# A change to a kernel

A Trainium2 kernel in Tile. Each change is traced through the code before it is run; then its result is given, and at the end why.

## The inputs

The reference program's inputs, by name, type and shape:

~~~text
x: float32 [625, 1024]
src: int32 [20000]
dst: int32 [20000]
edge_type_2: int32 [20000]
L0_gnn_ln_weight: float32 [1024]
L0_gnn_W_rel: float32 [2, 1024, 286]
L0_gnn_W_root: float32 [1024, 286]
L0_gnn_conv_bias: float32 [286]
L0_gnn_wo_weight: float32 [286, 1024]
L0_ffn_rW: float32 [1024, 8]
L0_ffn_rb: float32 [8]
L0_ffn_W1: float32 [8, 1024, 256]
L0_ffn_b1: float32 [8, 256]
L0_ffn_W2: float32 [8, 256, 1024]
L0_ffn_b2: float32 [8, 1024]
L0_ffn_sW1: float32 [2, 1024, 256]
L0_ffn_sb1: float32 [2, 256]
L0_ffn_sW2: float32 [2, 256, 1024]
L0_ffn_sb2: float32 [2, 1024]
~~~

## The kernel

This version passes the check below. Parts that the changes do not touch are left out, as marked.

~~~python
from contextlib import ExitStack
import concourse.bass as bass
import concourse.tile as tile
from concourse import mybir
from concourse._compat import with_exitstack
from concourse.masks import make_identity
F32 = mybir.dt.float32
F32R = mybir.dt.float32r
F16 = mybir.dt.float16
I32 = mybir.dt.int32
AF = mybir.ActivationFunctionType
ALU = mybir.AluOpType
AX = mybir.AxisListType
N = 625
NP = 626
D = 1024
E = 20000
R = 2
F = 286
FP = 288
H = 256
NE = 8
NS = 2
TP = 125
NT = N // TP
KD = D // 128
HK = H // 128
LN_EPS = 1e-5
T5_EPS = 1e-6
EP = 125
EC = E // EP
ER = EC // 2
SH = 313
SPLIT = 2048.0
ROUND = 1.5 * 2.0**23
CB = 8
NB = EC // CB
WIN = 63
BASE_STEP = 31
BASE_0 = -14
DVE_BLOCKS = ()
HN_POOL = ()
EARLY = 12
KEYS = R * N
DK = R * TP
RANKS = (1, 5, 2, 6, 3, 7, 4, 0)
CAPS = (2, 1, 2, 1, 2, 1, 2, 3)
CT0 = [sum(CAPS[:k]) for k in range(NE + 1)]
T0 = CT0[NE]
LATE = 128 * CT0[NE - 1]
XT = 5
NTILE = T0 + XT
UNITS = []
for _k in range(NE):
    for _a in range(0, CAPS[_k], 2):
        UNITS.append((_k, CT0[_k] + _a, min(2, CAPS[_k] - _a)))
FM = F - 256
ST = 96
def block_base(b):
    return BASE_STEP * b + BASE_0
@with_exitstack
def gnn_ffn_kernel(
    ctx: ExitStack,
    tc: tile.TileContext,
    x: bass.AP,
    src: bass.AP,
    dst: bass.AP,
    edge_type: bass.AP,
    ln_w: bass.AP,
    W_rel: bass.AP,
    W_root: bass.AP,
    conv_bias: bass.AP,
    wo: bass.AP,
    rW: bass.AP,
    rb: bass.AP,
    W1: bass.AP,
    b1: bass.AP,
    W2: bass.AP,
    b2: bass.AP,
    sW1: bass.AP,
    sb1: bass.AP,
    sW2: bass.AP,
    sb2: bass.AP,
    out: bass.AP,
):
    nc = tc.nc
    const = ctx.enter_context(tc.tile_pool(name="const", bufs=1))
    small = ctx.enter_context(tc.tile_pool(name="small", bufs=3))
    mem = ctx.enter_context(tc.tile_pool(name="mem", bufs=1))
    dram = ctx.enter_context(tc.tile_pool(name="dram", bufs=1, space=bass.MemoryType.DRAM))
    psum = ctx.enter_context(tc.tile_pool(name="psum", bufs=1, space=bass.MemoryType.PSUM))
    gnn = ExitStack()
    gmem = gnn.enter_context(tc.tile_pool(name="gmem", bufs=1))
    early = ExitStack()
    emem = early.enter_context(tc.tile_pool(name="emem", bufs=1))
    proj = ExitStack()
    pmem = proj.enter_context(tc.tile_pool(name="pmem", bufs=1, side="right"))
    def ps(tag, name):
        return psum.tile([128, 512], F32, tag=tag, name=name, bufs={"mm": 3, "ct": 3, "cb": 2}[tag])
    def column_pair(name):
        return [mem.tile([128, KD, NP], F32R, tag=f"col{i}", name=f"{name}{i}") for i in range(2)]
    def row_tile(shape, dtype, name):
        return mem.tile(shape, dtype, tag="row", name=name, bufs=5)
    def pair_tile(shape, dtype, name):
        return mem.tile(shape, dtype, tag="pair", name=name, bufs=2)
    def bcast_rows(v, parts):
        return bass.AP(tensor=v.tensor, offset=v.offset, ap=[[0, parts], [1, v.shape[0]]])
    def mm3(o, a, b, start, stop):
        nc.tensor.matmul(o, a[0], b[0], start=start, stop=False)
        nc.tensor.matmul(o, a[0], b[1], start=False, stop=False)
        nc.tensor.matmul(o, a[1], b[0], start=False, stop=stop)
    def low_part(lo, value, hi):
        nc.vector.tensor_tensor(lo, value, hi.bitcast(F32), op=ALU.subtract)
    xh = mem.tile([TP, NT, D], F32, name="xh")
    root = gmem.tile([TP, NT, 256 + ST], F32, name="root")
    lnw = root.rearrange("p t f -> p (t f)")[:, :D]
    wraw = {}
    def load_x(*tiles):
        for t in tiles:
            nc.sync.dma_start(xh[:, t, :], x[t * TP : (t + 1) * TP, :])
    def load_wg(r):
        v = (W_rel[r] if r < R else W_root).rearrange("(q k) f -> q k f", k=KD)
        if r < R:
            w = pair_tile([128, KD, F], F32, f"wgr_{r}")
            wraw[r] = [w[:, : KD // 2], w[:, KD // 2 :]]
        else:
            wraw[r] = [row_tile([128, KD // 2, F], F32, f"wgr_{r}_{i}") for i in range(2)]
        for i in range(2):
            nc.sync.dma_start(wraw[r][i], v[:, i * KD // 2 : (i + 1) * KD // 2])
    load_x(0)
    nc.scalar.dma_start(lnw, bcast_rows(ln_w, TP))
    load_x(1)
    load_wg(0)
    load_x(2, 3, 4)
    hns = {t: row_tile([TP, KD, 128], F32, f"hn_{t}") for t in range(3)}
    ei = row_tile([ER, 3, 2, EP], I32, "ei")
    for i, v in enumerate((dst, edge_type, src)):
        nc.sync.dma_start(ei[:, i], v.rearrange("(h r p) -> r h p", h=2, p=EP))
    load_wg(1)
    iota = const.tile([128, SH + 1], F16, name="iota")
    nc.gpsimd.iota(iota, pattern=[[1, SH + 1]], base=0, channel_multiplier=0,
                   allow_small_or_imprecise_dtypes=True)
    ident = const.tile([128, 128], F32, name="ident")
    make_identity(nc, ident)
    steps = const.tile([128, 2, 128], F16, name="steps")
    nc.vector.tensor_sub(steps[:, 1, :127], ident[:, 1:], ident[:, :127])
    nc.vector.tensor_scalar(steps[:, 0, :127], steps[:, 1, :127], 0.5, None, op0=ALU.mult)
    ones16 = const.tile([TP, 128], F16, name="ones16")
    nc.gpsimd.memset(ones16, 1.0)
    blk = const.tile([ER, 2], I32, name="blk")
    nc.gpsimd.iota(blk, pattern=[[ER, 2]], base=0, channel_multiplier=1)
    base2 = const.tile([ER, 2], F32, name="base2")
    nc.vector.tensor_scalar(blk, blk, 3, None, op0=ALU.arith_shift_right)
    nc.vector.tensor_scalar(base2, blk, 2.0 * BASE_STEP, 2.0 * BASE_0 - 0.5, op0=ALU.mult, op1=ALU.add)
    eT = emem.tile([EP, 3, EC], F32, name="eT")
    nkey, srcm, sval = eT[:, 0], eT[:, 1], eT[:, 2]
    def edges():
        ef = row_tile([ER, 3, 2, EP], F32, "ef")
        tmp = emem.tile([ER, 2, EP], F32, name="etmp")
        G = nc.gpsimd
        G.tensor_copy(ef[:, 1], ei[:, 1])
        G.tensor_scalar(tmp, ef[:, 1], -1.0, None, op0=ALU.add)
        G.tensor_mul(tmp, tmp, ef[:, 1])
        G.tensor_scalar(tmp, tmp, 0.5, 8192.0, op0=ALU.is_gt, op1=ALU.mult)
        G.tensor_add(tmp, tmp, ef[:, 1])
        G.tensor_scalar(ef[:, 0], ei[:, 0], 2.0, None, op0=ALU.mult)
        G.tensor_add(ef[:, 0], ef[:, 0], tmp)
        for h in range(2):
            G.tensor_scalar(ef[:, 0, h], ef[:, 0, h], -1.0, base2[:, h : h + 1], op0=ALU.mult, op1=ALU.add)
        G.tensor_scalar(tmp, ei[:, 2], SH - 0.5, None, op0=ALU.is_gt)
        G.tensor_scalar(ef[:, 2], tmp, SPLIT - 1.0, 1.0, op0=ALU.mult, op1=ALU.add)
        G.tensor_scalar(tmp, tmp, -float(SH), None, op0=ALU.mult)
        G.tensor_copy(ef[:, 1], ei[:, 2])
        G.tensor_add(ef[:, 1], ef[:, 1], tmp)
        return ef
    def edge_columns(ef):
        p = ps("mm", "p_edges")
        pv = p[:EP, : 3 * EC].rearrange("p (q h r) -> p q h r", q=3, h=2)
        for q in range(3):
            for h in range(2):
                nc.tensor.transpose(pv[:, q, h, :], ef[:, q, h, :], ident[:ER, :ER])
        nc.vector.tensor_copy(eT, p[:EP, : 3 * EC].rearrange("p (q c) -> p q c", q=3))
    ok = const.tile([TP, 1], F32, name="ok")
    n_far = const.tile([1, 1], I32, name="n_far")
    def outside():
        far = emem.tile([EP, EC + 1], F32, name="far")
        nc.vector.tensor_scalar(far[:, :EC], nkey, float(WIN), None, op0=ALU.add)
        nc.vector.tensor_mul(far[:, :EC], far[:, :EC], far[:, :EC])
        nc.vector.tensor_scalar(far[:, :EC], far[:, :EC], float(WIN) ** 2, None, op0=ALU.is_gt)
        nc.vector.tensor_reduce(far[:, EC:], far[:, :EC], axis=AX.X, op=ALU.add)
        far16 = emem.tile([EP, 1], F16, name="far16")
        nc.vector.tensor_copy(far16, far[:, EC:])
        p = ps("mm", "p_far")
        nc.tensor.matmul(p[:TP, :1], ones16[:, :TP], far16, start=True, stop=True)
        nc.vector.tensor_copy(n_far, p[:1, :1])
        nc.vector.tensor_scalar(ok, p[:TP, :1], 0.5, None, op0=ALU.is_lt)
    cb = emem.tile([TP, F], F32, name="cb")
    nc.scalar.dma_start(cb, bcast_rows(conv_bias, TP))
    rb_t = const.tile([TP, NE], F32, name="rb_t")
    nc.scalar.dma_start(rb_t, bcast_rows(rb, TP))
    rw_t = emem.tile([128, KD, NE], F32, name="rw_t")
    nc.scalar.dma_start(rw_t, rW.rearrange("(q k) e -> q k e", k=KD))
    NB1 = NS + NE
    vec = emem.tile([NB1, H], F32, name="vec")
    nc.scalar.dma_start(vec[:NS], sb1)
    nc.scalar.dma_start(vec[NS:], b1)
    def rsqrt(a, name):
        n = a.shape[-1]
        c = small.tile([TP, 3, 2 * NT], F32, tag="rsq", name=name)
        r, q, o = (c[:, i, :n] for i in range(3))
        nc.scalar.activation(r, a, AF.Ln)
        nc.scalar.activation(r, r, AF.Exp, scale=-0.5)
        nc.vector.tensor_mul(q, r, a)
        nc.vector.tensor_mul(q, q, r)
        nc.vector.tensor_scalar(q, q, -0.5, 1.5, op0=ALU.mult, op1=ALU.add)
        nc.vector.tensor_mul(o, r, q)
        return o
    def stats(row, mv, name):
        st = small.tile([TP, 2, 6], F32, tag="st", name=name + "s")
        for s in range(2):
            nc.vector.bn_stats(st[:, s, :], row[:, s * 512 : (s + 1) * 512])
        nc.vector.bn_aggr(mv, st.rearrange("p a b -> p (a b)"))
    def grouped(row):
        return row.rearrange("p (q k) -> p k q", k=KD)
    mvs = small.tile([TP, NT, 2], F32, name="mvs", bufs=1)
    rows = small.tile([TP, 3, NT], F32, name="rows", bufs=1)
    rstd, one, shift = (rows[:, i] for i in range(3))
    def measure(t):
        stats(xh[:, t, :], mvs[:, t], f"ln1_{t}")
    def center(t):
        if t not in hns:
            hns[t] = row_tile([TP, KD, 128], F32, f"hn_{t}")
        return nc.vector.scalar_tensor_tensor(hns[t], grouped(xh[:, t, :]), mvs[:, t, :1], grouped(lnw),
                                              op0=ALU.subtract, op1=ALU.mult).ins
    def scales(t0, t1):
        n, name = t1 - t0, f"ln1_{t0}"
        mean, var = mvs[:, t0:t1, 0], mvs[:, t0:t1, 1]
        a = small.tile([TP, 2 * NT], F32, tag="nrm", name=name + "a")
        nc.vector.tensor_scalar(a[:, :n], var, 1.0 + T5_EPS, T5_EPS * LN_EPS, op0=ALU.mult, op1=ALU.add)
        nc.vector.tensor_scalar(a[:, n : 2 * n], var, LN_EPS, None, op0=ALU.add)
        r = rsqrt(a[:, : 2 * n], name + "r")
        nc.vector.tensor_copy(rstd[:, t0:t1], r[:, :n])
        nc.vector.tensor_scalar(one[:, t0:t1], r[:, n : 2 * n], 1.0, None, op0=ALU.add)
        nc.vector.tensor_mul(shift[:, t0:t1], mean, r[:, n : 2 * n])
        nc.vector.tensor_scalar(shift[:, t0:t1], shift[:, t0:t1], -1.0, None, op0=ALU.mult)
    def to_columns(t, row, col, tags):
        for g in range(2):
            p = ps(tags[g], f"p_t{g}_{t}")
            pv = p[:, : 4 * TP].rearrange("p (k n) -> p k n", k=4)
            for k in range(4):
                nc.tensor.transpose(pv[:, k, :], row[:, 4 * g + k, :], ident[:TP, :TP])
            o = [c[:, 4 * g : 4 * g + 4, t * TP : (t + 1) * TP] for c in col]
            nc.scalar.copy(o[0], pv)
            low_part(o[1], pv, o[0])
    wg = {}
    def split_wg(r):
        hi = pmem.tile([128, KD, F], F32R, tag=f"wgh{r}", name=f"wgh_{r}")
        lo = pmem.tile([128, KD, F], F32R, tag=f"wgl{r}", name=f"wgl_{r}")
        for i in range(2):
            k = slice(i * KD // 2, (i + 1) * KD // 2)
            nc.scalar.copy(hi[:, k], wraw[r][i])
            low_part(lo[:, k], wraw[r][i], hi[:, k])
        wg[r] = (hi, lo)
    def project(m, r):
        p = ps("mm", f"p_proj_{m}_{r}")
        o = p[:TP, :F]
        rng = slice(m * TP, (m + 1) * TP)
        for k in range(KD):
            mm3(o, [c[:, k, rng] for c in nT], [c[:, k, :] for c in wg[r]], k == 0, k == KD - 1)
        scale = rstd[:, m : m + 1]
        if r < R:
            nc.scalar.activation(P[0][:, m, r, :F], o, AF.Copy, scale=scale)
            nc.vector.scalar_tensor_tensor(P[1][:, m, r, :F], o, scale, P[0][:, m, r, :F].bitcast(F32),
                                           op0=ALU.mult, op1=ALU.subtract)
        else:
            nc.scalar.activation(root[:, m, :F], o, AF.Copy, scale=scale)
            nc.gpsimd.tensor_add(root[:, m, :F], root[:, m, :F], cb)
    U = {}
    def count_block(b):
        p = ps("cb", f"p_cnt_{b}")
        for j in range(CB):
            c = b * CB + j
            oh_k = emem.tile([EP, 128], F16, tag="oh_k", name=f"ohk_{c}", bufs=8)
            if b in DVE_BLOCKS:
                nc.vector.tensor_scalar(oh_k, iota[:EP, :128], nkey[:, c : c + 1], 0.0, op0=ALU.add, op1=ALU.is_gt)
            else:
                nc.scalar.activation(oh_k, iota[:EP, :128], AF.Sign, bias=nkey[:, c : c + 1])
            oh_s = emem.tile([EP, SH + 1], F16, tag="oh_s", name=f"ohs_{c}", bufs=8)
            nc.vector.tensor_scalar(oh_s, iota[:EP, : SH + 1], srcm[:, c : c + 1], sval[:, c : c + 1],
                                    op0=ALU.is_equal, op1=ALU.mult)
            nc.tensor.matmul(p[:, : SH + 1], oh_k, oh_s, start=(j == 0), stop=(j == CB - 1))
        u = emem.tile([128, 2 * SH], F16, tag="U", name=f"U_{b}", bufs=5)
        t = emem.tile([128, SH], F32, tag="Ut", name=f"Ut_{b}", bufs=2)
        nc.scalar.activation(t, p[:, :SH], AF.Copy, scale=1.0 / SPLIT, bias=ROUND)
        nc.scalar.activation(u[:, SH:], t, AF.Copy, bias=-ROUND)
        last = nc.vector.scalar_tensor_tensor(u[:, :SH], u[:, SH:], -SPLIT, p[:, :SH], op0=ALU.mult, op1=ALU.add)
        U[b] = u
        return last.ins
    def block_keys(b):
        lo = R * block_base(b)
        return lo, lo + R * WIN
    CT = {}
    def blocks_of(d):
        return [b for b in range(NB) if block_keys(b)[0] < DK * (d + 1) and block_keys(b)[1] > DK * d]
    def source_major(d):
        pc = [ps("ct", f"p_ct_{d}_{i}") for i in range(3)]
        for n, b in enumerate(blocks_of(d)):
            k0, k1 = block_keys(b)
            a, z = max(k0, DK * d), min(k1, DK * (d + 1))
            for m in range(NT):
                at = 256 * (m % 2) + a - DK * d
                nc.tensor.matmul(pc[m // 2][:TP, at : at + z - a], U[b][:, m * TP : (m + 1) * TP],
                                 steps[:, int(b in DVE_BLOCKS), a - k0 : z - k0], start=(n == 0 and m % 2 == 0),
                                 stop=(b == blocks_of(d)[-1]), skip_group_check=True)
        ct = row_tile([TP, NT, R, TP], F32R, f"ct_{d}")
        for i in range(3):
            w = 2 if i < 2 else 1
            pv = pc[i][:TP].rearrange("p (m c) -> p m c", m=2)[:, :w, :DK].rearrange(
                "p m (n r) -> p m r n", r=R)
            nc.scalar.activation(ct[:, 2 * i : 2 * i + w], pv, AF.Copy, scale=ok)
        CT[d] = ct
    def means(d, r, p):
        o = root[:, d, :F]
        inv = small.tile([TP, 2], F32, tag="inv", name=f"inv_{d}_{r}")
        nc.vector.tensor_scalar(inv[:, 0:1], p[:TP, F : F + 1], 1.0, None, op0=ALU.max)
        nc.vector.reciprocal(inv[:, 1:2], inv[:, 0:1])
        nc.vector.scalar_tensor_tensor(o, p[:TP, :F], inv[:, 1:2], o, op0=ALU.mult, op1=ALU.add)
    def aggregate(d):
        for r in range(R):
            p = ps("mm", f"p_agg_{d}_{r}")
            for m in range(NT):
                for i in range(2):
                    nc.tensor.matmul(p[:TP, :FP], CT[d][:, m, r, :], P[i][:, m, r, :],
                                     start=(m == 0 and i == 0), stop=(m == NT - 1 and i == 1))
            means(d, r, p)
    def stack3(row, at, n, name):
        hi = small.tile([TP, 32], F32R, tag="hi3", name=name)
        v = row[:, at : at + n]
        nc.vector.tensor_copy(hi[:, :n], v)
        low = row[:, at + 64 : at + 64 + n]
        nc.vector.tensor_sub(low, v, hi[:, :n].bitcast(F32))
        nc.vector.tensor_copy(row[:, at : at + 64].rearrange("p (a b) -> p a b", a=2)[:, :, :n],
                              hi[:, :n].bitcast(F32)[:, None, :].to_broadcast([TP, 2, n]))
    def elu(d):
        z = root[:, d, :F]
        e = gmem.tile([TP, F], F32, tag="elu", name=f"elu_{d}", bufs=2)
        nc.vector.tensor_scalar(e, z, 0.0, None, op0=ALU.min)
        nc.scalar.activation(e, e, AF.Exp)
        nc.vector.scalar_tensor_tensor(z, e, -1.0, z, op0=ALU.add, op1=ALU.max)
        stack3(root[:, d, :], 256, FM + 1, f"elhi_{d}")
    def general():
        cols = [mem.tile([128, KD * NP], F32, tag=f"col{i}", name=f"gen{i}") for i in range(2)]
        C32 = [cols[0][:TP, m * KEYS : (m + 1) * KEYS] for m in range(NT - 1)] + [cols[1][:TP, :KEYS]]
        P32 = cols[1][:TP, KEYS : KEYS + NT * R * FP].rearrange("p (m r f) -> p m r f", m=NT, r=R)
        aux = pmem.tile([TP, 2 * EC], F32, tag="wgh0", name="gen_aux")
        srcf, gkey = aux[:, :EC], aux[:, EC:]
        giota = pmem.tile([TP, KEYS], F16, tag="wgh1", name="giota")
        step = 418
        goh = pmem.tile([EP, 2, N + 1 + step], F16, tag="wgh2", name="goh")
        nc.gpsimd.iota(giota, pattern=[[1, KEYS]], base=0, channel_multiplier=0,
                       allow_small_or_imprecise_dtypes=True)
        nc.vector.tensor_scalar(srcf, sval, 1.5, float(SH), op0=ALU.is_gt, op1=ALU.mult)
        nc.vector.tensor_add(srcf, srcf, srcm)
        for b in range(NB):
            cs = slice(b * CB, (b + 1) * CB)
            nc.vector.tensor_scalar(gkey[:, cs], nkey[:, cs], -1.0, float(R * block_base(b)) - 0.5,
                                    op0=ALU.mult, op1=ALU.add)
        nc.vector.tensor_tensor(P32, P[0].bitcast(F32), P[1].bitcast(F32), op=ALU.add)
        for c0 in range(0, KEYS, step):
            cn = min(step, KEYS - c0)
            accs = [ps("ct", f"g_{c0}_{m}") if m < 3 else ps("cb", f"g_{c0}_{m}") for m in range(NT)]
            for c in range(EC):
                oh_s, oh_k = goh[:, c % 2, :N], goh[:, c % 2, N + 1 :]
                nc.vector.tensor_scalar(oh_s, giota[:EP, :N], srcf[:, c : c + 1], None, op0=ALU.is_equal)
                nc.vector.tensor_scalar(oh_k[:, :cn], giota[:EP, c0 : c0 + cn], gkey[:, c : c + 1], None,
                                        op0=ALU.is_equal)
                for m in range(NT):
                    nc.tensor.matmul(accs[m][:TP, :cn], oh_s[:, m * TP : (m + 1) * TP], oh_k[:, :cn],
                                     start=(c == 0), stop=(c == EC - 1))
            for m in range(NT):
                nc.vector.tensor_copy(C32[m][:, c0 : c0 + cn], accs[m][:TP, :cn])
        for d in range(NT):
            for r in range(R):
                p = ps("mm", f"g_agg_{d}_{r}")
                for m in range(NT):
                    lhs = C32[m][:, d * DK : (d + 1) * DK].rearrange("p (n r) -> p r n", r=R)[:, r, :]
                    nc.tensor.matmul(p[:TP, :FP], lhs, P32[:, m, r, :], start=(m == 0), stop=(m == NT - 1))
                means(d, r, p)
    bT = const.tile([128, HK, NB1], F32, name="bT")
    def transpose_b1():
        p = ps("mm", "p_vec")
        for t in range(HK):
            nc.tensor.transpose(p[:, t * NB1 : (t + 1) * NB1], vec[:, t * 128 : (t + 1) * 128],
                                ident[:NB1, :NB1])
        nc.vector.tensor_copy(bT, p[:, : HK * NB1].rearrange("p (t e) -> p t e", t=HK))
    ysc = dram.tile([NTILE * 128, D], F32, name="ysc")
    def fill_further():
        at, end = T0 * 128, NTILE * 128
        while at < end:
            n = min(N, end - at)
            nc.sync.dma_start(ysc[at : at + n, :], x[:n, :])
            at += n
    rws = const.tile([128, KD, 2 * NE], F32R, name="rws")
    def split_router():
        nc.vector.tensor_copy(rws[:, :, :NE], rw_t)
        low_part(rws[:, :, NE:], rw_t, rws[:, :, :NE])
    nc.scalar.preload_act_table_set("natural_log_exp_and_others")
    nT = column_pair("nT")
    def columns_of_norm(t):
        centered = center(t)
        to_columns(t, hns[t], nT, ("ct", "ct"))
        return centered
    P = {}
    def place_projections():
        for i in range(2):
            P[i] = pair_tile([TP, NT, R, FP], F32R, f"P{i}")
        nc.gpsimd.memset(P[0][:, :, :, F:].bitcast(F32), 0.0)
        nc.gpsimd.memset(P[0][:, :, :, F : F + 1].bitcast(F32), 1.0)
        nc.gpsimd.memset(P[1][:, :, :, F:].bitcast(F32), 0.0)
    ready = [blocks_of(d)[-1] for d in range(NT)]
    units = [(m, r) for r in range(R + 1) for m in range(NT)]
    def next_projections(n):
        for _ in range(n):
            if units:
                project(*units.pop(0))
    place_projections()
    measure(0)
    centered = columns_of_norm(0)
    measure(1)
    scales(0, 2)
    columns_of_norm(1)
    with tc.issue_after(centered):
        split_wg(0)
    ef = edges()
    next_projections(1)
    for t in range(2, NT):
        measure(t)
    scales(2, NT)
    for t in range(2, NT):
        columns_of_norm(t)
        next_projections(1)
    split_router()
    next_projections(1)
    load_wg(2)
    split_wg(1)
    edge_columns(ef)
    nc.gpsimd.memset(root[:, :, F:], 0.0)
    nc.vector.tensor_copy(root[:, :, F], shift)
    blocks = list(range(NB))
    def next_block():
        b = blocks.pop(0)
        count_block(b)
        if b in ready:
            source_major(ready.index(b))
    for n in range(EARLY):
        if n == 1:
            outside()
            transpose_b1()
        if n == 2:
            split_wg(2)
        next_projections(-(-len(units) // (EARLY - n)))
        next_block()
    far_reg = nc.values_load(n_far[:1, :1], min_val=0, max_val=E)
    with tc.If(far_reg > 0):
        general()
    proj.close()
    ws = ctx.enter_context(tc.tile_pool(name="ws", bufs=1, side="right"))
    wsp = [ctx.enter_context(tc.tile_pool(name="wsp0", bufs=1, side="right"))]
    raws, pairs, splits = [], {}, [0]
    def raw_tile(name):
        return ws.tile([128, 2 * D], F32, tag="raw", name=name, bufs=3)
    w1_of = lambda v: v.rearrange("p (k t q) -> p k t q", k=KD, t=HK)
    w2_of = lambda v: v.rearrange("p (t d) -> p t d", t=HK)
    def split(raw, name, shape):
        i = splits[0] % 3
        splits[0] += 1
        v = wsp[min(i, 1)].tile([128, 2, 2 * D], F32R, tag=f"split{i}", name=name)
        for c in (slice(0, D), slice(D, 2 * D)):
            nc.scalar.copy(v[:, 0, c], raw[:, c])
            low_part(v[:, 1, c], raw[:, c], v[:, 0, c])
        return shape(v[:, 0]), shape(v[:, 1])
    wor = raw_tile("wor")
    nc.sync.dma_start(wor.rearrange("p (t m) -> p t m", t=2), wo[:256].rearrange("(t p) m -> p t m", p=128))
    wos = row_tile([ST, D], F32, "wos")
    for g in range(3):
        nc.gpsimd.memset(wos[32 * g : 32 * g + 32], 0.0 if g == 1 else 1.0)
        nc.sync.dma_start(wos[32 * g : 32 * g + FM], wo[256:])
    def load_static(w, name):
        raw = raw_tile(name)
        if "w1" in name:
            nc.sync.dma_start(raw, w.rearrange("(p k) h -> p (k h)", p=128))
        else:
            nc.sync.dma_start(w2_of(raw), w.rearrange("(t p) d -> p t d", p=128))
        raws.append((raw, name))
    load_static(sW1[0], "s1w1")
    wo_hi, wo_lo = split(wor, "wo", w2_of)
    wo_st = gmem.tile([ST, D], F32R, name="wo_st")
    nc.scalar.copy(wo_st, wos)
    low_part(wo_st[32:64], wos[32:64], wo_st[32:64])
    load_static(sW1[1], "s2w1")
    load_static(sW2[0], "s1w2")
    def split_next():
        raw, name = raws.pop(0)
        pairs[name] = split(raw, name, w1_of if "w1" in name else w2_of)
    eTs = {}
    def columns_of_elu(d):
        p = ps("ct", f"p_elT_{d}")
        pv = p[:, : 3 * TP].rearrange("p (k n) -> p k n", k=3)
        for k in range(3):
            n = 128 if k < 2 else ST
            nc.tensor.transpose(pv[:n, k, :], root[:, d, 128 * k : 128 * k + n], ident[:TP, :TP])
        hi = gmem.tile([128, 3, TP], F32R, tag="eTh", name=f"eTh_{d}", bufs=2)
        lo = gmem.tile([128, 2, TP], F32R, tag="eTl", name=f"eTl_{d}", bufs=2)
        nc.scalar.copy(hi[:, :2], pv[:, :2])
        nc.scalar.copy(hi[:ST, 2], pv[:ST, 2])
        low_part(lo, pv[:, :2], hi[:, :2])
        eTs[d] = (hi, lo)
    h2s = {}
    h2d = dram.tile([N, D], F32, name="h2d")
    def output_proj(d):
        hi, lo = eTs[d]
        for s in range(2):
            cols = slice(s * 512, (s + 1) * 512)
            p = ps("mm", f"p_y_{d}_{s}")
            for k in range(2):
                mm3(p[:TP, :], [hi[:, k, :], lo[:, k, :]], [wo_hi[:, k, cols], wo_lo[:, k, cols]], k == 0, False)
            nc.tensor.matmul(p[:TP, :], hi[:ST, 2, :], wo_st[:, cols], start=False, stop=True)
            nc.vector.scalar_tensor_tensor(xh[:, d, cols], xh[:, d, cols], one[:, d : d + 1], p[:TP, :],
                                           op0=ALU.mult, op1=ALU.add)
        mv = small.tile([TP, 2], F32, tag="mv2", name=f"mv2_{d}")
        stats(xh[:, d, :], mv, f"ln2_{d}")
        mean, var = mv[:, :1], mv[:, 1:]
        a = small.tile([TP, 1], F32, tag="va", name=f"va_{d}")
        nc.vector.tensor_scalar(a, var, LN_EPS, None, op0=ALU.add)
        rstd = rsqrt(a, f"ln2_{d}r")
        nb = small.tile([TP, 1], F32, tag="nb2", name=f"nb2_{d}")
        nc.vector.scalar_tensor_tensor(nb, mean, -1.0, rstd, op0=ALU.mult, op1=ALU.mult)
        h2 = row_tile([TP, KD, 128], F32, f"h2_{d}")
        nc.scalar.activation(h2, grouped(xh[:, d, :]), AF.Identity, scale=rstd, bias=nb)
        nc.sync.dma_start(h2d[d * TP : (d + 1) * TP, :], h2.rearrange("p k q -> p (k q)"))
        h2s[d] = h2
    h2T = column_pair("h2T")
    for c in h2T:
        nc.gpsimd.memset(c[:, :, N:].bitcast(F32), 0.0)
    gates = const.tile([TP, NT, NE], F32, name="gates")
    def gate(d0, d1):
        n = (d1 - d0) * TP + (d1 - d0) % 2
        p = ps("ct", f"p_gate_{d0}")
        for k in range(KD):
            for i in range(2):
                nc.tensor.matmul(p[: 2 * NE, :n], rws[:, k, :], h2T[i][:, k, d0 * TP : d0 * TP + n],
                                 start=(k == 0 and i == 0), stop=(k == KD - 1 and i == 1))
        g = gmem.tile([2 * NE, 2 * TP], F32, tag="gT", name=f"gT_{d0}")
        nc.scalar.copy(g[:, :n], p[: 2 * NE, :n])
        p = ps("ct", f"p_gateT_{d0}")
        for d in range(d0, d1):
            o = p[:TP, (d - d0) * 2 * NE : (d - d0 + 1) * 2 * NE]
            nc.tensor.transpose(o, g[:, (d - d0) * TP : (d - d0 + 1) * TP], ident[: 2 * NE, : 2 * NE])
        for d in range(d0, d1):
            o = p[:TP, (d - d0) * 2 * NE : (d - d0 + 1) * 2 * NE]
            nc.vector.tensor_add(gates[:, d], o[:, :NE], rb_t)
            nc.vector.tensor_add(gates[:, d], gates[:, d], o[:, NE:])
            order_gates(d)
        n = d1 - d0
        top = small.tile([TP, 2], F32, tag="top", name=f"top_{d0}")[:, :n]
        nc.vector.tensor_reduce(top, gates[:, d0:d1], axis=AX.X, op=ALU.max)
        nc.vector.tensor_sub(ex[:, d0:d1], gates[:, d0:d1], top[:, :, None].to_broadcast([TP, n, NE]))
        return nc.scalar.activation(ex[:, d0:d1], ex[:, d0:d1], AF.Exp).ins
    lower = const.tile([128, NE, NE], F32, name="lower")
    nc.gpsimd.iota(lower, pattern=[[1, NE], [-1, NE]], base=0, channel_multiplier=0,
                   allow_small_or_imprecise_dtypes=True)
    nc.vector.tensor_scalar(lower, lower, 0.0, None, op0=ALU.is_gt)
    order = const.tile([TP, NT, NE], F32, name="order")
    ex = const.tile([TP, NT, NE], F32, name="ex")
    sel16 = const.tile([TP, NT, NE], F16, name="sel16")
    def order_gates(d):
        full = [TP, NE, NE]
        t = gmem.tile([TP, 2, NE, NE], F32, tag="order", name=f"order_{d}")
        other = gates[:, d, None, :].to_broadcast(full)
        own = gates[:, d, :, None].to_broadcast(full)
        nc.vector.tensor_tensor(t[:, 0], other, own, op=ALU.is_equal)
        nc.vector.tensor_tensor(t[:, 1], other, own, op=ALU.is_gt)
        nc.vector.tensor_mul(t[:, 0], t[:, 0], lower[:TP])
        nc.vector.tensor_add(t[:, 1], t[:, 1], t[:, 0])
        nc.vector.tensor_reduce(order[:, d], t[:, 1], axis=AX.X, op=ALU.add)
        nc.vector.tensor_scalar(sel16[:, d], order[:, d], 1.5, None, op0=ALU.is_lt)
    for s in range(NT + 2):
        if s < NT:
            while len(CT) <= s:
                next_block()
            aggregate(s)
            elu(s)
        if 0 < s <= NT:
            columns_of_elu(s - 1)
            output_proj(s - 1)
        if blocks:
            next_block()
        if not blocks and len(wsp) == 1:
            early.close()
            wsp.append(ctx.enter_context(tc.tile_pool(name="wsp1", bufs=1, side="right")))
        if len(wsp) > 1 and splits[0] < 3:
            split_next()
        if 1 < s:
            to_columns(s - 2, h2s[s - 2], h2T, ("ct", "ct"))
        if s in (3, 5, 6):
            softened = gate(s - 3 if s < 6 else 4, s - 1)
    gnn.close()
    ffn = ctx.enter_context(tc.tile_pool(name="ffn", bufs=1))
    def fi(shape, name):
        return ffn.tile(shape, F32, name=name)
    def counted(name, pattern, mult=0, base=0, parts=128):
        t = ffn.tile([parts] + [n for _, n in pattern], F32, name=name)
        nc.gpsimd.iota(t, pattern=pattern, base=base, channel_multiplier=mult,
                       allow_small_or_imprecise_dtypes=True)
        return t
    FULL = [128, NE, NE]
    erow = counted("erow", [[1, NE]])
    pcol = counted("pcol", [[128, HK]], mult=1)
    tok = counted("tok", [[TP, NT]], mult=1, base=1)
    tri = ffn.tile([TP, TP], F16, name="tri")
    tri32 = ffn.tile([TP, TP], F32, tag="hf", name="tri32", bufs=2)
    nc.gpsimd.iota(tri32, pattern=[[1, TP]], base=0, channel_multiplier=-1, allow_small_or_imprecise_dtypes=True)
    nc.vector.tensor_scalar(tri, tri32, 0.0, None, op0=ALU.is_gt)
    table = fi([128, 3, NE], "table")
    capc = fi([128, NE], "capc")
    rrow = fi([128, NE], "rrow")
    for k in range(NE):
        nc.gpsimd.memset(rrow[:, k : k + 1], float(RANKS[k]))
        nc.gpsimd.memset(table[:, 0, k : k + 1], 128.0 * CAPS[k])
        nc.gpsimd.memset(table[:, 1, k : k + 1], 128.0 * CT0[k])
        nc.gpsimd.memset(capc[:, k : k + 1], (63.5 - 128.0 * CAPS[k]) / 128.0)
    slots = fi([TP, 2, NT], "slots")
    w2c = fi([TP, 2, NT], "w2c")
    sidx = ffn.tile([TP, 4, NT], I32, name="sidx")
    wch = fi([TP, 4, NT], "wch")
    tidx = ffn.tile([128, NTILE], I32, name="tidx")
    widx = ffn.tile([128, 1 + HK, NE], I32, name="widx")
    xwidx = ffn.tile([128, 1 + HK, XT], I32, name="xwidx")
    n_x = ffn.tile([128, 1], I32, name="n_x")
    bk = fi([128, NE, HK], "bk")
    bx = fi([128, XT, HK], "bx")
    wst = {}
    def rows_of(idx, expert):
        nc.vector.tensor_scalar(idx[:, 0], expert, 128.0, pcol[:, :1], op0=ALU.mult, op1=ALU.add)
        for t in range(HK):
            nc.vector.tensor_scalar(idx[:, 1 + t], expert, float(H), pcol[:, t : t + 1], op0=ALU.mult, op1=ALU.add)
    def route():
        V = nc.vector
        t_a = ffn.tile([128, 1024], F32, tag="y", name="t_a", bufs=2)
        t_c = ffn.tile([128, 512], F32, tag="hT", name="t_c", bufs=2)
        def part(t, at, shape):
            n = 1
            for m in shape[1:]:
                n *= m
            v = t[: shape[0], at : at + n]
            names = "abcd"[: len(shape) - 1]
            return v.rearrange(f"p ({' '.join(names)}) -> p {' '.join(names)}",
                               **{c: m for c, m in zip(names, shape[1:])})
        wide = [TP, NT, NE]
# ... lines 660 to 702 left out
        slot = fi(wide, "slot")
# ... lines 704 to 721 left out
        at = ffn.tile([TP, 2, NT, 128], F16, tag="hT", name="at", bufs=2)
        tile_of = part(t_c, 128, [TP, 2, NT, NTILE])
        tile16 = ffn.tile([TP, 2, NT, NTILE], F16, name="tile16")
# ... lines 725 to 740 left out
        V.reciprocal(tot[:, 1], tot[:, 0])
        w = row_tile([TP, NT, ST], F32, "w")
        nc.gpsimd.memset(w, 0.0)
        V.memset(w[:, :, :NS], 1.0)
# ... lines 745 to 762 left out
        tiles = erow[:, :XT, None].to_broadcast(xs)
# ... lines 764 to 773 left out
    def order_picks():
        V = nc.vector
# ... lines 776 to 789 left out
    def output_biases():
        v = pair_tile([ST, D + NP], F32R, "bias")
        b2x, wT = v[:, :D], v[:, D : D + N]
        nc.scalar.copy(b2x, b2r)
        low_part(b2x[32:64], b2r[32:64], b2x[32:64])
        for a, b in ((0, 3), (3, NT)):
            p = ps("mm", f"p_wT_{a}")
            for d in range(a, b):
                nc.tensor.transpose(p[:ST, (d - a) * TP : (d - a + 1) * TP], wst[0][:, d, :], ident[:TP, :TP])
            nc.vector.tensor_copy(wT[:, a * TP : b * TP], p[:ST, : (b - a) * TP])
        return b2x, wT
    W1v = W1.rearrange("e (p k) h -> (e p) (k h)", p=128)
    W2v = W2.rearrange("e h d -> (e h) d")
    def gather(o, table, idx):
        nc.gpsimd.indirect_dma_start(out=o, out_offset=None, in_=table,
                                     in_offset=bass.IndirectOffsetOnAxis(ap=idx, axis=0))
    def gather_w1(raw, idx, k):
        gather(raw, W1v, idx[:, 0, k : k + 1])
    def gather_w2(raw, idx, k):
        for t in range(HK):
            gather(raw[:, t * D : (t + 1) * D], W2v, idx[:, 1 + t, k : k + 1])
    def load_ranked(k, j):
        name = f"w{j + 1}_{k}"
        raw = raw_tile(name)
        (gather_w2 if j else gather_w1)(raw, widx, k)
        raws.append((raw, name))
    CUTS = ((0, 314), (314, NP))
    def hidden_tile(name):
        return ffn.tile([128, 314], F32, tag="hf", name=name, bufs=2)
    def shared_in(i, cut):
        w1 = pairs[f"s{i + 1}w1"]
        a, z = CUTS[cut]
        for t in range(HK):
            p = ps("mm", f"p_h_{i}_{t}_{a}")
            for k in range(KD):
                mm3(p[:, : z - a], [c[:, k, t, :] for c in w1], [c[:, k, a:z] for c in h2T], k == 0, k == KD - 1)
            hf = hidden_tile(f"hs_{i}_{t}_{a}")
            with tc.issue_after(softened):
                nc.scalar.activation(hf[:, : z - a], p[:, : z - a], AF.Gelu, bias=bT[:, t, i : i + 1])
            nc.vector.tensor_copy(shs[i][:, 0, t, a:z], hf[:, : z - a])
            low_part(shs[i][:, 1, t, a:z], hf[:, : z - a], shs[i][:, 0, t, a:z])
    xgs, xgTs, hTs = {}, {}, {}
    def fetch(u):
        _, t0, n = UNITS[u]
        xgs[u] = []
        for i in range(n):
            xg = row_tile([128, D], F32, f"xg_{u}_{i}")
            gather(xg, h2d, tidx[:, t0 + i : t0 + i + 1])
            xgs[u].append(xg)
    def turn(u, tiles):
        c = mem.tile([128, 2 * KD * 256], F32R, tag=f"col{turns[0] % 2}", name=f"xgT_{u}")
# ... lines 841 to 845 left out
        for i, xg in enumerate(tiles):
            for g in range(2):
# ... lines 848 to 853 left out
                low_part(o[1], pv, o[0])
        return xgT
    turns = [0]
    def hidden(u, w1, xgT, n, bias):
        hT = ffn.tile([128, 2, HK, 256], F32R, tag="hT", name=f"hT_{u}", bufs=2)
        for t in range(HK):
# ... lines 860 to 876 left out
            low_part(hT[:, 1, t, :n], hf, hT[:, 0, t, :n])
        return hT
    def results(u, w2, hT, t0, n):
        for i in range(n):
            y = ffn.tile([128, D], F32, tag="y", name=f"y_{u}_{i}", bufs=2)
            rng = slice(i * 128, (i + 1) * 128)
            for s in range(2):
                cols = slice(s * 512, (s + 1) * 512)
                p = ps("ct", f"p_o_{u}_{i}_{s}")
                for k in range(HK):
                    mm3(p, [hT[:, j, k, rng] for j in range(2)], [c[:, k, cols] for c in w2], k == 0, k == HK - 1)
                nc.scalar.copy(y[:, cols], p)
            at = (t0 + i) * 128
            nc.sync.dma_start(ysc[at : at + 128, :], y)
    def first_layer(u):
        k, _, n = UNITS[u]
        hTs[u] = hidden(u, pairs[f"w1_{k}"], xgTs.pop(u), n * 128, bk[:, k])
    def second_layer(u):
        k, t0, n = UNITS[u]
        results(u, pairs[f"w2_{k}"], hTs.pop(u), t0, n)
# ... lines 897 to 899 left out
    def load_next():
        if stream:
            k, j = stream.pop(0)
            if k < NE:
                load_ranked(k, j)
            else:
                load_static(sW2[1], "s2w2")
# ... lines 907 to 920 left out
    route()
    b2r = row_tile([ST, D], F32, "b2r")
    nc.gpsimd.memset(b2r, 0.0)
    for g in range(3):
# ... lines 925 to 946 left out
    def collect(d, c):
        yg = row_tile([TP, D], F32, f"yg_{d}_{c}")
        gather(yg, ysc[: (LATE, T0 * 128, NTILE * 128, NTILE * 128)[c]], sidx[:, c, d : d + 1])
        ygs[d, c] = yg
    def combine(d, c):
        nc.vector.scalar_tensor_tensor(xh[:, d, :], ygs.pop((d, c)), wch[:, c, d : d + 1], xh[:, d, :],
                                       op0=ALU.mult, op1=ALU.add)
    def store(d):
        nc.sync.dma_start(out[d * TP : (d + 1) * TP, :], xh[:, d, :])
    last_of = {k: max(u for u in range(len(UNITS)) if UNITS[u][0] == k) for k in range(NE)}
    NU = len(UNITS)
# ... lines 958 to 985 left out
    def further(i):
        raw = raw_tile(f"xw1_{i}")
        gather_w1(raw, xwidx, i)
        xg = row_tile([128, D], F32, f"xxg_{i}")
        gather(xg, h2d, tidx[:, T0 + i : T0 + i + 1])
        w1 = split(raw, f"xw1_{i}", w1_of)
# ... lines 992 to 995 left out
        if i + 1 < XT:
            with tc.If(x_reg > i + 1):
                further(i + 1)
    with tc.If(x_reg > 0):
        fill_further()
        further(0)
# ... lines 1002 to 1006 left out
_INS = [
# ... lines 1008 to 1011 left out
_OUTS = [((N, D), "float32")]
def kernel(**inputs):
    import numpy as _np
    import concourse.bacc as _bacc
    import concourse.tile as _tile
    from concourse import mybir as _mybir
    from concourse.bass_utils import run_bass_kernel_spmd as _run
    nc = _bacc.Bacc("TRN2", target_bir_lowering=False, num_devices=1)
    arrays, args = {}, []
    for name in _INS:
        a = _np.ascontiguousarray(inputs[name])
        arrays[f"in_{name}_dram"] = a
        args.append(nc.dram_tensor(f"in_{name}_dram", a.shape, _mybir.dt.from_np(a.dtype), kind="ExternalInput").ap())
    for i, (shape, dtype) in enumerate(_OUTS):
        dt = _mybir.dt.from_np(_np.dtype(dtype))
        args.append(nc.dram_tensor(f"out_{i}_dram", shape, dt, kind="ExternalOutput").ap())
    with _tile.TileContext(nc) as tc:
        gnn_ffn_kernel(tc, *args)
    r = _run(nc, [arrays], core_ids=[0])
    return r.results[0]["out_0_dram"]
~~~

## The check

Each version is built for the chip and then run in the instruction-level simulator with its race detector on. The run must end, and the outputs must be finite and agree with the reference within bounds. A version can fail by a data race, a semaphore race, a deadlock, NaN or inf, wrong values, a read of memory that it has not written, or a refusal by the build. The simulator fills memory that was never written with NaN and refuses most reads of bytes that still belong to an earlier tile. Tile gives a tile its slot at its first write; tiles of one tag take their slots in the order in which the code first writes them, while other ready work may be reordered; a deadlock over slots is found when the kernel is built.

## Change 1, to the kernel above

~~~diff
--- before.py
+++ after.py
@@ -407,9 +407,8 @@
     nc.scalar.preload_act_table_set("natural_log_exp_and_others")
     nT = column_pair("nT")
     def columns_of_norm(t):
-        centered = center(t)
+        center(t)
         to_columns(t, hns[t], nT, ("ct", "ct"))
-        return centered
     P = {}
     def place_projections():
         for i in range(2):
@@ -424,25 +423,30 @@
             if units:
                 project(*units.pop(0))
     place_projections()
-    measure(0)
-    centered = columns_of_norm(0)
-    measure(1)
-    scales(0, 2)
-    columns_of_norm(1)
-    with tc.issue_after(centered):
+    ET = mybir.EngineType
+    with tc.manual_schedule(engines={ET.DVE, ET.Activation, ET.PE}):
+        measure(0)
+        columns_of_norm(0)
+        measure(1)
         split_wg(0)
+        columns_of_norm(1)
+        scales(0, 2)
+        next_projections(1)
+        measure(2)
+        columns_of_norm(2)
+        next_projections(1)
+        measure(3)
+        measure(4)
+        scales(2, NT)
+        columns_of_norm(3)
+        next_projections(1)
+        columns_of_norm(4)
+        next_projections(1)
+        split_wg(1)
+        next_projections(1)
     ef = edges()
-    next_projections(1)
-    for t in range(2, NT):
-        measure(t)
-    scales(2, NT)
-    for t in range(2, NT):
-        columns_of_norm(t)
-        next_projections(1)
     split_router()
-    next_projections(1)
     load_wg(2)
-    split_wg(1)
     edge_columns(ef)
     nc.gpsimd.memset(root[:, :, F:], 0.0)
     nc.vector.tensor_copy(root[:, :, F], shift)
~~~

### Trace

**Step 1. The hunks.**
- Hunk 1: `columns_of_norm` drops its return value. It touches row tag `row` (hn tiles), PSUM tag `ct` and nT. Its only consumer was `tc.issue_after(centered)`.
- Hunk 2a: a `tc.manual_schedule(engines={ET.DVE, ET.Activation, ET.PE})` block replaces free scheduling for measure, columns_of_norm, scales, split_wg and next_projections. It touches mvs, rows, nT, wg (pmem tags wgh0/wgl0/wgh1/wgl1), PSUM tags `mm` and `ct`, and P (tag `pair`).
- Hunk 2b: `split_wg(1)` moves into the block, after five projections. The sixth projection follows it.
- Hunk 2c: `edges()` moves after the block, so `ef` now follows hn_3 and hn_4 in tag `row`. `load_wg(2)` follows `split_router()`.

**Step 2. Names.** The parameter `centered` was read only at `with tc.issue_after(centered):`, which is removed. The later `softened` is a separate value from `gate`. `ET` is bound on the line before its use, and `mybir` is imported. `center(t)` still creates `hns[3]` and `hns[4]` through `if t not in hns`. No name is left dangling.

**Step 3. Values read before being written.** `center(t)` reads `mvs[:, t, :1]`.
- measure(0) precedes columns 0, and measure(1) precedes columns 1.
- measure(2) precedes columns 2, and measures 3 and 4 precede columns 3 and 4.

`project(m, r)` reads `rstd[:, m : m + 1]`. `units` is built with r outermost, so the pops are (0,0), (1,0), (2,0), (3,0), (4,0), (0,1).
- (0,0) comes after scales(0, 2), and (1,0) also has rstd 1.
- (2,0) comes after columns 3, and scales(2, NT) stands before that.
- nT columns: (0,0) needs columns 0, and (1,0) needs columns 1. (2,0) needs columns 2, (3,0) needs columns 3 and (4,0) needs columns 4.
- In the code the pops fall after columns 1, after columns 2, after columns 3, after columns 4 and after split_wg(1). That is five pops.

Correction to step 1: the block has five `next_projections(1)` calls, so split_wg(1) follows four projections. The original also had five (1 + 3 + 1), so `units` ends at the same length. The last pop in the block is (4,0), and (0,1) is taken later in the EARLY loop, when wg[1] exists. Each value is ordered by the text.

**Step 4. Tag `row`, 5 slots.** The order of first writes was hn_0, hn_1, hn_2, ei, ef, hn_3, hn_4, wgr_2_0, wgr_2_1. It is now hn_0, hn_1, hn_2, ei, hn_3, hn_4, ef, wgr_2_0, wgr_2_1.
- hn_3 takes the fifth slot, and hn_4 needs hn_0 gone. The transposes in columns_of_norm(0), earlier in the block, release hn_0.
- ef needs a slot such as hn_1's, which is released by columns 1.
- wgr_2_0 and wgr_2_1 need two of hn_2, ei and hn_3. ei is released by the gpsimd work of `edges()`, which depends on ei, base2 and the ef slot only.

No cycle arises here.

**Step 5. PSUM tags.** Each `columns_of_norm` takes two `ct` slots of three, and each is emptied by the copy and subtraction of the same group. In order on PE, ACT and DVE, the group for g=0 is transposed, copied and subtracted before g=1's ops in the text. `project` takes one `mm` slot of three, emptied by its own activation and `scalar_tensor_tensor`. The fourth projection's matmuls need the first one's evacuation, so it matters whether that evacuation can run. The next step follows it.

**Step 6. Tag `pair`, 2 slots.** `pair_tile` has `bufs=2`. Its users in order:
- `wgr_0` (load_wg(0), DMA write)
- `wgr_1` (load_wg(1), DMA write)
- `P0` and `P1` (`P[i] = pair_tile([TP, NT, R, FP], F32R, f"P{i}")`)

The two raw weight tiles fill both slots. P0 gets a slot when one raw tile is released, and P1 needs the other released as well. `wgr_0` is last read in split_wg(0) and `wgr_1` in split_wg(1), by `nc.scalar.copy(hi[:, k], wraw[r][i])` and `low_part(lo[:, k], wraw[r][i], hi[:, k])`. `general()` does not read wraw. P1 therefore has no memory until the ACT and DVE instructions of split_wg(1) have read wgr_1.

The first writer of P1 in the text is `nc.gpsimd.memset(P[1][:, :, :, F:].bitcast(F32), 0.0)`. GpSimd is outside the manual set, so it can simply wait. Another writer is in project(0, 0):
`nc.vector.scalar_tensor_tensor(P[1][:, m, r, :F], o, scale, P[0][:, m, r, :F].bitcast(F32), ...)`
That is a DVE instruction, and DVE is in the manual set.

**Step 7. Does anything let that DVE write go before split_wg(1), or split_wg(1) go before it?** In the earlier version the same textual inversion existed: `next_projections(1)` came before `split_wg(1)`. It was harmless because ready work may be reordered. split_wg(1) needs only wgr_1 and its own pmem tags, so the scheduler could issue it while the P1 writes of the first projections waited. It needs no PSUM slot either, so the three `mm` slots held by waiting projections did not block it.

The new block names DVE, Activation and PE as engines whose order is taken from the code. Taking that meaning from its name and arguments, the DVE order is:
- measure(0), columns 0, measure(1), split_wg(0) low parts
- columns 1, scales(0, 2)
- project(0,0)'s write of P1
- further work, and only then split_wg(1)'s low parts

The cycle is:
- project(0,0)'s DVE write waits for P1's slot.
- P1's slot waits for the release of wgr_1.
- The release waits for split_wg(1)'s `low_part` on DVE.
- That `low_part` waits, by fixed DVE order, for project(0,0)'s write.

The ACT half does not break the cycle, because the release depends on all accessors. The sizes do not break it either: two slots are shared by the tag whatever the shapes are. P0 is fine, since split_wg(0) stands before the first projection.

**Step 8. Could P1 take wgr_0's slot instead, leaving P0 to wait?** First writes follow the code, and P0's memsets come first, so P0 takes wgr_0's slot. Even with the slots swapped, project(0,0) also writes P0 by `nc.scalar.activation(P[0][:, m, r, :F], ...)` on ACT. Both tiles are needed and only one slot is free before split_wg(1), so the cycle stands on either assignment.

**Step 9. Remaining places.** lnw is a view of root. The first other root writes are the r == R projections and the memset after `edge_columns(ef)`, both after all centers in the text. They are tracked as accesses to one tile. No new operand form appears: every instruction is an old one moved. The `If` and later code are untouched.

**Step 10. Weighing.** The P1/wgr_1 cycle does not depend on timing and is met when slots are allotted, before any data runs. The uncertain part is how strictly `manual_schedule` pins order, on which the Trainium skill does not say. If it only biased the order, the version would behave like the old one. With the order pinned as written, the forecast is a deadlock over tag `pair`, found at build.

Verdict before the run: it deadlocks (chance of passing: 9 in 100).

### Result

The version deadlocked.

~~~text
DeadlockException: Deadlock detected!
Tile P1_137 (needed by I-140, InstMemset from kernel.py::418) is waiting for a slot of tag 'pair' of pool 'mem' (bufs=2); all of that tag's slots are held by P0_136, wgr_1_96.
If the tiles on a line above must be live at the same time, raise bufs= for their tag or give some of them another tag.
  line 1032, in kernel: with _tile.TileContext(nc) as tc:
~~~

## Trying a fix

Steps 6 and 7 found it: P1_137, needed by memset I-140, waits on `pair` (bufs=2) while P0_136 and wgr_1_96 hold it. The repair must read wgr_1 before the first projection; moving `split_wg(1)` ahead keeps the pinned block and adds no memory.

~~~diff
--- before.py
+++ after.py
@@ -432,4 +432,5 @@
         columns_of_norm(1)
         scales(0, 2)
+        split_wg(1)
         next_projections(1)
         measure(2)
@@ -443,5 +444,4 @@
         columns_of_norm(4)
         next_projections(1)
-        split_wg(1)
         next_projections(1)
     ef = edges()
~~~

With wgr_1 read on Activation and DVE before any projection, its slot goes to P1, and the pinned DVE write of `project(0, 0)` no longer stands in front of its own release. The split uses its own tags wgh1 and wgl1, so no space is added. In code order the `row`, `ct` and `mm` slots are all released earlier than they are needed. What remains is a hidden fault in how the pinned block meets the unpinned work around it. Chance of passing: 83 in 100.

The patched version passed the check.

The run confirms that moving `split_wg(1)` breaks the cycle and the check found no second fault behind it; the patched version was not run on a chip. It cures the fault and keeps the pinned block; in the pinned order of Activation and DVE the second split now stands before the evacuation of every projection. "must read wgr_1 before the first projection" is too strong: another tag for `wgr_1` or P1 also breaks the wait, space permitting.

## Why change 1 failed

A tile of a full tag gets its slot once every accessor of an earlier tile there is done, so no access to the old tile may stand, in a pinned engine's order, behind an instruction that waits, directly or through others, for the new one. That a tile gets its slot at its first write comes from the check's text, and that the holders keep P1 waiting comes from the message; the pinning is read from `manual_schedule(engines=...)`. Before the change, free reordering let `split_wg(1)` go ahead of the waiting projection writes.

On a chip. The build stops while the instructions are being ordered, so no program exists and nothing reaches a chip.

The trace in hindsight. Steps 6 and 7 decided it, and step 6 even names the waiting P1 memset.

Step 1 is false in "after five projections. The sixth projection follows it": four precede `split_wg(1)` and the fifth follows. Step 3 corrects this, though it first lists six pops before settling on five. Step 4 is also false in its two lists of first writes, since it puts `hn_0` to `hn_2` where their tiles are declared. They are first written in `center(t)`, so the order was ei, hn_0, hn_1, ef, hn_2, hn_3, hn_4 and became ei, hn_0, hn_1, hn_2, hn_3, hn_4, ef, with the two halves of `wgr_2` last in both. This did not affect the verdict, which rests on tag `pair`. Step 2 calls `centered` a parameter, but it is a variable. Step 6's list of the users of `pair` leaves out the later `shs` and `bias` tiles, which play no part in the cycle.

Step 7 rested on a guess at what `manual_schedule` means, and step 10 treated that as the uncertain part. The deadlock fits strict pinning, and so does the pass of the patched version, where only the place of `split_wg(1)` differs. Step 8's swapped assignment did not occur: `P0` had its slot.

To carry over. When a change pins engines to code order, check for each tag whose tiles must share slots that no access to the old tile stands, in an engine's pinned order, behind an instruction that waits, directly or through others, for the new tile. Free scheduling may have been hiding an inversion.
